# A change to a kernel

A Trainium2 kernel in raw Bass. Each change is traced through the code before it is run; then its result is given, and at the end why.

## The inputs

The reference program's inputs, by name, type and shape:

~~~text
x: float32 [16, 64, 256]
ctx_1024: float32 [16, 1601, 256]
L0_xattn_Wq: float32 [256, 256]
L0_xattn_bq: float32 [256]
L0_xattn_Wk: float32 [256, 256]
L0_xattn_bk: float32 [256]
L0_xattn_Wv: float32 [256, 256]
L0_xattn_bv: float32 [256]
L0_xattn_Wo: float32 [256, 256]
L0_xattn_bo: float32 [256]
L0_xattn_w1: float32 [64, 3]
L0_xattn_b1: float32 [64]
L0_xattn_w2: float32 [64, 64]
L0_xattn_b2: float32 [64]
L0_xattn_w3: float32 [1, 64]
L0_xattn_b3: float32 [1]
L0_attn_ln_g: float32 [256]
L0_attn_ln_b: float32 [256]
L0_attn_mix_w: float32 [256, 1, 3]
L0_attn_mix_b: float32 [256]
L0_attn_Wi: float32 [256, 256]
L0_attn_bi: float32 [256]
L0_attn_Wsin: float32 [256, 64]
L0_attn_bsin: float32 [64]
L0_attn_Wd: float32 [256, 64]
L0_attn_bd: float32 [64]
L0_attn_Wsel: float32 [256, 64]
L0_attn_bsel: float32 [64]
L0_attn_Wso: float32 [64, 256]
L0_attn_bso: float32 [256]
L0_attn_Wg: float32 [256, 256]
L0_attn_bg: float32 [256]
L0_attn_Wout: float32 [256, 256]
L0_attn_bout: float32 [256]
L0_ffn_w_gate: float32 [704, 256]
L0_ffn_w_up: float32 [704, 256]
L0_ffn_w_down: float32 [256, 704]
~~~

## The kernel

This version passes the check below. Parts that the changes do not touch are left out, as marked.

~~~python
from contextlib import ExitStack
import concourse.bass as bass
from concourse import mybir
ALU = mybir.AluOpType
ACT = mybir.ActivationFunctionType
AX = mybir.AxisListType
F32 = mybir.dt.float32
F32R = mybir.dt.float32r
I32 = mybir.dt.int32
P = 128
B = 16
SQ = 64
D = 256
DB = D // P
NTOK = B * SQ
TILES = NTOK // P
H = 16
HD = D // H
SK = 1601
NPAIR = H // 2
PPB = NPAIR // DB
QT4 = H // 4
RT = P // PPB
CH = [(0, 400), (400, 400), (800, 400), (1200, 401)]
NCH = len(CH)
CW = max(w for _, w in CH)
KTILES = (SK + P - 1) // P
KLAST = SK - (KTILES - 1) * P
KEVEN = KLAST + KLAST % 2
GW = 4 * P
S1U = NCH * NPAIR
VU = (KTILES + 1) // 2
S2U = VU * PPB
DH = 64
SD = 64
FF = 704
FT = (FF + P - 1) // P
FLAST = FF - (FT - 1) * P
FC = FF // 2
QB = 16
EPS = 1e-5
NPR = 5
VR = D + D // 2
NKF = 2
LOG_T_MAX = 2.302585092994046
LOG_T_MIN = -LOG_T_MAX
STEPS = S1U
HALF = P // 2
def before(u):
    return (u - 3, 0) if u >= 3 else ((S1U - 3, S1U - 2, S1U - 1)[(u + 1) % 3], 1)
def unit1(u):
    return u // NPAIR, S1_P[u]
PJ_PLAN = [(1, ("k", 4, 0)), (3, ("v", 4, 0)), (5, ("k", 5, 0)), (9, ("v", 5, 0)), (11, ("k", 6, 0)),
           (12, ("v", 6, 0)), (13, ("m",)), (17, ("k", 0, 1)), (19, ("v", 0, 1)), (21, ("k", 1, 1)), (23, ("v", 1, 1)),
           (25, ("k", 2, 1)), (27, ("v", 2, 1)), (29, ("k", 3, 1)), (31, ("v", 3, 1))]
N_M = sum(w[0] == "m" for _, w in PJ_PLAN)
N_OLD = sum(w[0] != "m" and w[-1] == 0 for _, w in PJ_PLAN)
N_NEW = len(PJ_PLAN) - N_M - N_OLD
CTX_AT = {1: (5, 0), 9: (6, 0), 11: (0, 1), 15: (1, 1), 20: (2, 1), 24: (3, 1), 28: (4, 1)}
UNTIL = [(lo + w - 1) // (2 * P) for lo, w in CH]
S2_IDLE = (38, 39)
S2_AT = [s for s in range(14, 14 + S2U + 2) if s not in S2_IDLE]
S1_P = [0, 1, 2, 3, 4, 5, 6, 7, 2, 3, 0, 1, 4, 5, 6, 7] + 2 * list(range(NPAIR))
STATS_AT = [1, 3, 8, 10]
MLP_AT = {5: 0, 6: 1, 7: 2}
N_MLP = len(MLP_AT)
W_AT, GELU_AT, C_AT = 2, 5, 9
FIN_AT = [14, 15]
QUERIES_AT = 22
COL = {}
for _n, _w in [("bq", 2), ("bk", 2), ("bv", 2), ("b1", 1), ("b2", 1), ("b3", 1), ("ln_g", 2), ("ln_b", 2),
               ("mix_w", 6), ("mix_b", 2), ("bi", 2), ("bsin", 1), ("bd", 1), ("bsel", 1), ("bso", 2), ("bg", 2)]:
    COL[_n] = sum(w for _, w in COL.values()), _w
NCOL = sum(w for _, w in COL.values())
NCST = 4
QN, QN_HEAD = 10, 6
WQ_CALLS = 6
WT_USES = 9
TL_USES = 15
NCONST, NLATE = 5 + 2 + 16, 8
SC_DIFF, SC_SUMS, SC_VAR, SC_CLIP, SC_N = 2, 7, 15, 16, 22
FIN_PV, FIN_RCP, FIN_N = 4, 6, 8
SETUP_KV = 6 * DB
SETUP_HALVES = SETUP_KV + 4
SETUP_MV = SETUP_LN = SETUP_HALVES + 2 * TILES
SETUP_ALL = SETUP_LN + TILES + DB + 3 + 3
WQ_SLOT = {0: {6: 0, 12: 1, 18: 2, 24: 3}, 1: {10: 4, 16: 5}}
W_SLOT = {1: {12: 0, 14: 1, 16: 2, 18: 3, 21: 4, 24: 5}, 2: {12: 6, 14: 7, 16: 8}}
T_AT = {"wo": 20, "h_t": 26, "state": 29, "u": 31, "g": 33, "y": 42, "out": 44, "x_t": 51, "gate0": 53, "up0": 55,
        "gate1": 57, "up1": 60, "h_t0": 75, "h_t1": 77, "down": 78}
LN_AT = [22, 24, 46]
X1_AT, Z_AT = 25, 43
QUANT_AT = {LN_AT[2] + 1: (0, range(0, 4), range(0, 5)), LN_AT[2] + 2: (0, range(5, 7), range(5, 10)),
            T_AT["up1"] + 2: (1, range(0, 2), range(0, 2)), T_AT["up1"] + 3: (1, range(2, 4), range(2, 5)),
            68: (1, range(5, 7), range(5, 10))}
QUANT_POOL_AT = {LN_AT[2] + 1: (0, range(4, 5)), LN_AT[2] + 2: (0, range(7, 10)), T_AT["up1"] + 3: (1, range(4, 5)),
                 68: (1, range(7, 10))}
TD_STEPS = ["x1a", "bn2", "ag2", "xin", "bn3", "ag3", "h0", "c1g0", "c1g1", "c2g0", "c2g1", "c3g0", "c3g1", "dec",
            "dec2", "drive", "selh", "zero", "scan", "ss", "gg", "y0", "y1", "x2a", "bn4", "ag4", "xn4", "gate0", "up0",
            "gate1", "up1", "outs"]
TD = {n: i for i, n in enumerate(TD_STEPS)}
TD_N = len(TD_STEPS)
TA_STEPS = ["ht0", "ht1", "xst", "dec", "sel", "u0", "u1", "g0", "g1", "xq", "th0", "th1", "hq0", "hq1"]
TA = {n: i for i, n in enumerate(TA_STEPS)}
TA_N = len(TA_STEPS)
TG_STEPS = ["xt", "var2", "rstd2", "var3", "rstd3", "x1", "base", "zm", "zt", "var4", "rstd4"]
TG = {n: i for i, n in enumerate(TG_STEPS)}
TG_N = len(TG_STEPS)
class Slot:
    def __init__(self, it, r, b=None, back=0):
        self.it, self.r, self.b, self.back = it, r, b, back
        self.first = 1 if b is None else 0
        self.par = r % 2
        self.tail = b is None or 3 <= b <= B + 2
        self.last = None
        if back == 0 and r == 1 and (b is None or 5 <= b <= B + 3):
            self.last = Slot(it, r, b, 1)
    def lin(self, k, c=0):
        return self.it * (2 * k) + (2 * k * self.first + k * self.r + c)
    def tile(self, k, c=0):
        return self.it * k + (c - k + k * self.first - k * self.back)
    def prev(self):
        if self.b is None:
            return Slot(self.it, self.r - 1)
        return Slot((self.b - 2) // 2, 1 + (self.b - 2) % 2, self.b - 1)
    def unit(self, step, lag):
        return (self, step - lag) if step >= lag else (self.prev(), STEPS + step - lag)
    def second(self, step, lag):
        at, s = (step - lag, self)
        if at < S2_AT[0]:
            at, s = STEPS + at, self.prev()
        return s, (S2_AT.index(at) if at in S2_AT else S2U)
    def td(self, name):
        return self.tile(TD_N, 1 if name is None else TD[name] + 2)
    def ta(self, name):
        return self.tile(TA_N, TA[name] + 1)
    def tg(self, name):
        return self.tile(TG_N, TG[name] + 1)
    def quant_alone(self):
        return self.b is not None and self.b >= B + 2
    def tl(self, use):
        return self.tile(TL_USES, use + 1)
    def qc(self, call):
        return self.tile(2 * QN, QN * (WQ_CALLS + call + 1))
    def q32(self, off):
        return self.it * 128 + 128 * ((self.r + off) // 2 + 1 + self.first)
    def context_at(self, step):
        return step in CTX_AT and self.has(*((-1, B - 2) if CTX_AT[step][1] else (0, B - 1)))
    def place(self, w, off):
        return (self.par + off + w) % NKF
    def has(self, lo, hi):
        return self.b is None or lo <= self.b <= hi
    def pj(self, n):
        if self.b is None:
            return self.lin(N_M + N_OLD + N_NEW, N_NEW + N_OLD + N_NEW - (N_M + N_OLD + N_NEW) + n)
        full = N_M + N_OLD + N_NEW
        if self.b == -1:
            return n
        if self.b == 0:
            return N_NEW + n
        if self.b <= B - 1:
            return N_NEW + N_OLD + N_NEW + full * (self.b - 1) + n
        return N_NEW + N_OLD + N_NEW + full * (B - 2) + N_M + N_OLD + n
    def after(self, what):
        return next(use + 1 for _, use, w in self.plan() if w == what)
    def plan(self):
        got = []
        for step, what in PJ_PLAN:
            if what[0] == "m":
                ok = self.has(1, B)
            elif what[-1] == 0:
                ok = self.has(0, B - 1)
            else:
                ok = self.has(-1, B - 2)
            if ok:
                got.append((step, self.pj(len(got)), what))
        return got
def need(eng, sem, value):
    if isinstance(value, int) and value <= 0:
        return
    eng.wait_ge(sem, value)
def run(eng, slot):
    for b in (-1, 0, 1, 2, 3, 4):
        slot(Slot((b - 1) // 2, 1 + (b - 1) % 2, b))
    with eng.bass.Fori(1, B // 2 - 2, engines=(eng.engine,), hint_back_edge=True) as it:
        slot(Slot(it, 1))
        slot(Slot(it, 2))
    for b in range(B - 1, B + 4):
        slot(Slot((b - 1) // 2, 1 + (b - 1) % 2, b))
def build(nc, t, q_dram, out):
    ctx = ExitStack()
    with ctx:
        def sb(name, shape, dt=F32):
            return ctx.enter_context(nc.sbuf_tensor(name, shape, dt))
        def ps(name):
            return ctx.enter_context(nc.psum_tensor(name, [P, 512], F32))
        def sem(name):
            return ctx.enter_context(nc.semaphore(name))
# ... lines 199 to 222 left out
        cr = sb("cr", [P, NKF, 2, DB, 2 * P], F32R)
        kt = [sb(f"kt{i}", [P, DB, SK + 2]) for i in range(2)]
        vt = [sb(f"vt{i}", [P, KTILES * VR]) for i in range(2)]
        xs = xn = vt[1][:, 0:TILES * D].rearrange("p (a b) -> p a b", b=D)
        xnt = kt[1][:, :, 0:NTOK]
        def vblocks(i):
            return vt[i][:, :].rearrange("p (k n) -> p k n", n=3 * HD)
        def vhead(i, k, m, g, r, j):
            at = VR * k + 3 * HD * (4 * g + 2 * (r // 2) + j) + HD * (r % 2)
            return vt[i][0:m, at:at + 2 * HD]
        qbd = [sb(f"qbd{i}", [P, DB, P]) for i in range(2)]
        q2bd = [sb(f"q2bd{i}", [P, DB, P]) for i in range(2)]
# ... lines 235 to 262 left out
        def part(n):
            taken[0] += n
            return late[:, taken[0] - n:taken[0]]
# ... lines 266 to 279 left out
        pvp = ps("pvp")
        pjp = ps("pjp")
        tlp = ps("tlp")
        kv_in, x_in, consts_in = (sem(n) for n in ("kv_in", "x_in", "consts_in"))
# ... lines 284 to 295 left out
        s1_full, s1_max, s1_exp, s1_sum = (sem(n) for n in ("s1_full", "s1_max", "s1_exp", "s1_sum"))
        pj_full, pj_free = sem("pj_full"), sem("pj_free")
        ks_part, ks_ready = sem("ks_part"), sem("ks_ready")
        mlp_full, mlp_free = sem("mlp_full"), sem("mlp_free")
# ... lines 300 to 311 left out
        def col(name, k=0, n=P):
            return cols[0:n, COL[name][0] + k:COL[name][0] + k + 1]
# ... lines 314 to 318 left out
            def wide(x):
                return x.unsqueeze(2).to_broadcast([P, nb, QB])
# ... lines 321 to 345 left out
        def blocks16(v):
            return v.rearrange("p (a b) -> p a b", b=QB)
        def hidden_rows(call):
            v = (xn4, hb)[call]
            return blocks16(v[:, :]), v.shape[1] // QB
        def weight_rows(call):
            if call < 4:
                v = (gate_raw, up_raw)[call // 2][:, 3 * (call % 2):3 * (call % 2) + 3, :].rearrange("p a b -> p (a b)")
            else:
                v = down_raw[:, call - 4, :]
            return blocks16(v), v.shape[1] // QB, QN * call
        block = ctx.enter_context(nc.Block())
        def bank_of(s, what):
            return tlp if s.b == -1 and what[0] == "v" else pjp
        def span(start, size):
            return slice(start, start + size) if isinstance(start, int) else bass.ds(start, size)
        @block.sync
        def _(sp):
            def rowblocks(name):
                return t[name].rearrange("(c p) n -> p c n", p=P)
            def load_context(w, batch):
                lo = 2 * P * w
                n = min(2 * P, SK - lo)
                sp.dma_start(stage[:, w, :, 0:n], t["ctx"][batch, :, lo:lo + n]
                             .rearrange("a (c p) k -> p (a c) k", p=P)).then_inc(ctx_in[w], 16)
# ... lines 371 to 389 left out
            for q in range(8):
# ... lines 391 to 393 left out
                sp.dma_start(wo[rows_, :, :], order[g, i, a, :, :, :]).then_inc(consts_in, 16)
                sp.dma_start(bvs[rows_, :, :], bias[i, a, :, :, lo:lo + DB]).then_inc(consts_in, 16)
            sp.wait_ge(setup_act, 8)
            sp.dma_start(q_dram.rearrange("(g p) n -> p g n", p=P), qt).then_inc(q_out, 16)
            sp.wait_ge(q_out, 16)
            def load_queries(par, start):
                src = q_dram[:, span(start, SQ)].rearrange("(g r d) n -> r d g n", g=DB, d=HD)
                for r in range(2 * PPB):
                    i = r % 2
                    sp.dma_start(qbd[par][HD * r:HD * r + HD, :, SQ * i:SQ * i + SQ], src[r, :, :, :]
                                 ).then_inc(q_in[par], 16)
            sp.wait_ge(q_zero, 1)
            load_queries(0, 0)
            def slot(s):
                if s.tail and s.r == 1:
# ... lines 409 to 411 left out
                    sp.dma_start(xt[:, :], t["x"][span(s.tile(P), P), :]).then_inc(xt_in, 16)
# ... lines 413 to 421 left out
                if s.last:
                    need(sp, td, s.last.td("outs"))
                    sp.dma_start(out[span(s.last.tile(P), P), :], outs[:, :]).then_inc(out_done, 16)
# ... lines 425 to 437 left out
        def _(pe):
            pe.wait_ge(setup, SETUP_KV)
            def queries():
                pe.wait_ge(x_in, 16 * 4)
                banks = [s1p[0], s1p[1], s1p[2], s2p[0]]
                for k in range(4):
                    g, half = k % 2, k // 2
                    pe.wait_ge(setup, SETUP_LN + 4 * (half + 1))
                    for j in range(4):
                        mm = nc.tensor.transpose(banks[k][:, P * j:P * j + P], xn[:, 4 * half + j, P * g:P * g + P],
                                                 ident[:, :])
                    mm.then_inc(setup_pe, 1)
                for k in range(4):
                    g, half = k % 2, k // 2
                    pe.wait_ge(setup_act, 4)
                    for d in range(DB):
                        mm = nc.tensor.matmul(banks[k][:, :], wq[:, d, P * g:P * g + P],
                                              xnt[:, d, 512 * half:512 * half + 512], start=(d == 0), stop=(d == DB - 1))
                    mm.then_inc(setup_pe, 1)
                pe.wait_ge(setup_act, 8)
                pe.wait_ge(consts_in, 16 * NCONST)
                pe.wait_ge(setup, SETUP_ALL)
            def project(s, use, what):
                if what[0] == "m":
                    need(pe, s2_exp, s.lin(S2U, -S2U))
                    need(pe, sc, s.lin(SC_N, 0))
                    for g in range(DB):
                        mm = nc.tensor.matmul(s2p[1][:, P * g:P * g + P], sx[:, g, :], ident[:, :], start=True, stop=True)
                    mm.then_inc(pj_full, 1)
                    return
                need(pe, pj_free, use - 1 if s.b == -1 else use)
                _, w, off = what
                bank = bank_of(s, what)
                need(pe, ctx_lo, s.lin(VU, VU * off + w + 1))
                parts = [(0, 0, 0), (0, 0, 1), (0, 1, 0), (0, 1, 1), (1, 0, 0), (1, 0, 1)]
                c = cr[:, s.place(w, off), :, :, :]
                if what[0] == "k":
                    n = 2 * P if w < VU - 1 else KEVEN
                    for g in range(DB):
                        for cp, wp, d in parts:
                            mm = nc.tensor.matmul(bank[:, 2 * P * g:2 * P * g + n], wkv[:, 0, wp, d, P * g:P * g + P],
                                                  c[:, cp, d, 0:n], start=(cp + wp + d == 0),
                                                  stop=((cp, d) == (1, 1)))
                else:
                    for j in range(min(2, KTILES - 2 * w)):
                        m = P if 2 * w + j < KTILES - 1 else KLAST
                        for cp, wp, d in parts:
                            mm = nc.tensor.matmul(bank[0:m, D * j:D * j + D], c[:, cp, d, P * j:P * j + m],
                                                  wkv[:, 1, wp, d, :], start=(cp + wp + d == 0),
                                                  stop=((cp, d) == (1, 1)))
                mm.then_inc(pj_full, 1)
            def temperature(s, n):
                need(pe, mlp_free, s.lin(N_MLP, n - N_MLP))
# ... lines 491 to 522 left out
            def unit2(v):
                k = 2 * (v // PPB)
                return k, (S1_P[S2_AT[v] % STEPS] + 2) % PPB, [min(P, SK - P * (k + i)) for i in range(min(2, KTILES - k))]
            def scores2(s, units):
# ... lines 527 to 536 left out
                for i in range(len(unit2(units[0])[2])):
                    for g in range(DB):
                        for v in units:
# ... lines 540 to 543 left out
                            mm = nc.tensor.matmul(s2p[v % 2][0:ms[i], at:at + P],
                                                  kt[1 - s.par][rows, g, lo:lo + ms[i]], q2bd[1 - s.par][rows, g, :],
                                                  start=False, stop=True, skip_group_check=True)
                            if i == len(ms) - 1 and g == DB - 1:
                                mm.then_inc(s2_full, 1)
            def values(s, v):
                k, r, ms = unit2(v)
                if v == 0:
                    need(pe, vt_ones, 2)
                    need(pe, fin_c, s.lin(FIN_N, FIN_PV - 2 * FIN_N))
                need(pe, s2_exp, s.lin(S2U, v + 1 - S2U))
                for i in range(len(ms)):
                    for g in range(DB):
                        for j in range(2):
                            q = 2 * g + j
                            at = P * (DB * i + g) + SQ * j
                            mm = nc.tensor.matmul(pvp[32 * q:32 * q + 32, SQ * r:SQ * r + SQ],
                                                  vhead(1 - s.par, k + i, ms[i], g, r, j),
                                                  pring[0:ms[i], v % NPR, at:at + SQ],
                                                  start=(v == 0 and i == 0), stop=(k + i == KTILES - 1),
                                                  skip_group_check=True)
# ... lines 565 to 588 left out
            def tail(s, pos, now):
                def blocks(w, rhs):
                    for g in range(DB):
                        for d in range(DB):
                            last = nc.tensor.matmul(tlp[:, P * g:P * g + P], w[:, d, P * g:P * g + P], rhs[:, d, :],
                                                    start=(d == 0), stop=(d == DB - 1))
                    return last
                if pos == T_AT["wo"]:
                    need(pe, fin_c, s.lin(FIN_N, -FIN_N))
                    pe.wait_ge(wt_out, WT_USES)
                    need(pe, td, s.td(None))
                    if s.has(1, B):
                        need(pe, mlp_free, s.lin(N_MLP, 0))
                    for g in range(DB):
# ... lines 603 to 621 left out
                elif pos == T_AT["y"]:
                    need(pe, td, s.td("ss"))
                    if now.has(1, B):
                        need(pe, mlp_free, now.lin(N_MLP, 0))
                    else:
# ... lines 627 to 654 left out
                elif pos in (T_AT["h_t0"], T_AT["h_t1"]):
                    c = 0 if pos == T_AT["h_t0"] else 1
                    if c == 0:
                        need(pe, qc, s.qc(1))
                        if now.has(1, B):
                            need(pe, mlp_free, now.lin(N_MLP, 0))
                    else:
# ... lines 662 to 675 left out
            def slot(s):
                plan = {step: (use, what) for step, use, what in s.plan()}
                for step in range(STEPS):
                    if s.b == -1 and step == QUERIES_AT:
                        queries()
                    if step % 2 == 0:
                        if s.has(0, B - 1):
                            scores(s, step)
                            scores(s, step + 1)
                        s_, v = s.second(step, 0)
                        if s_.has(1, B) and v < S2U:
                            scores2(s_, (v, v + 1))
                        if step in MLP_AT and s.has(1, B):
                            temperature(s, MLP_AT[step])
                        s_, v = s.second(step, 2)
                        if s_.has(1, B) and v < S2U:
                            values(s_, v)
                            values(s_, v + 1)
                    if step in plan:
                        project(s, *plan[step])
                    if step % 2 == 1 and step in MLP_AT and s.has(1, B):
                        temperature(s, MLP_AT[step])
                    if s.b in W_SLOT and step in W_SLOT[s.b]:
                        weights(s, W_SLOT[s.b][step])
                    if s.last:
                        tail(s.last, step + 2 * STEPS, s)
                    if s.tail:
                        tail(s, step + STEPS * (s.r - 1), s)
            run(pe, slot)
        @block.scalar
        def _(act):
            def queries():
                banks = [s1p[0], s1p[1], s1p[2], s2p[0]]
                for k in range(4):
                    g, half = k % 2, k // 2
                    act.wait_ge(setup_pe, k + 1)
                    nc.scalar.activation(xnt[:, g, 512 * half:512 * half + 512], banks[k][:, :],
                                         ACT.Identity).then_inc(setup_act, 1)
                act.wait_ge(setup, SETUP_HALVES)
                for k in range(4):
                    g, half = k % 2, k // 2
                    act.wait_ge(setup_pe, 4 + k + 1)
                    nc.scalar.activation(qt[:, g, 512 * half:512 * half + 512], banks[k][:, :], ACT.Identity,
                                         bias=halves[:, 4 + g:5 + g], scale=0.25).then_inc(setup_act, 1)
            def project(s, use, what):
                need(act, pj_full, use + 1)
                if what[0] == "v":
                    _, w, off = what
                    n = PPB * min(2, KTILES - 2 * w)
                    m = P if w < VU - 1 else KLAST
                    bank = bank_of(s, what)
                    nc.scalar.activation(
                        vblocks((s.par + off) % 2)[0:m, 4 * PPB * w:4 * PPB * w + 2 * n, :]
                        .rearrange("p k (a e) -> p k a e", a=3)[:, :, 0::2, :],
                        bank[0:m, 0:n * 4 * HD].rearrange("p (k a e) -> p k a e", a=2, e=HD),
                        ACT.Identity).then_inc(pj_free, 1)
                    return
                if what[0] == "m":
                    nc.scalar.activation(shrow[:, :, :].rearrange("p a b -> p (a b)"), s2p[1][:, 0:DB * P],
                                         ACT.Identity).then_inc(pj_free, 1)
                    return
                _, w, off = what
                m = 2 * P if w < VU - 1 else KLAST
                lo = 2 * P * w
                nc.scalar.activation(kt[(s.par + off) % 2][:, :, lo:lo + m],
                                     pjp[:, :].rearrange("p (g k) -> p g k", g=DB)[:, :, 0:m],
                                     ACT.Identity).then_inc(pj_free, 1)
            def gelu(s, n):
                need(act, mlp_full, s.lin(N_MLP, n + 1 - N_MLP))
                nc.scalar.activation(hid[:, n, :], tlp[0:DH, 0:H], ACT.Gelu,
                                     bias=col("b1" if n == 0 else "b2", 0, DH)).then_inc(mlp_free, 1)
            def split_context(s, w, off):
                need(act, ctx_in[w], s.lin(16, 16 * off + 16))
                if w < NKF:
                    need(act, pj_full, s.after(("v", VU + w - NKF, 0)) if s.has(0, B) else 0)
                elif ("v", w - NKF, off) in [what for _, _, what in s.plan()]:
                    need(act, pj_full, s.after(("v", w - NKF, off)))
                else:
                    need(act, pj_full, s.prev().after(("v", w - NKF, 1)))
                n = 2 * P if w < VU - 1 else KEVEN
                nc.scalar.activation(cr[:, s.place(w, off), 0, :, 0:n], stage[:, w, :, 0:n],
                                     ACT.Identity).then_inc(ctx_hi, 1)
            def exp1(s, u):
                c, p = unit1(u)
                w = CH[c][1]
                need(act, s1_max, s.lin(S1U, u + 1))
                was, back = before(u)
                need(act, s1_sum, s.lin(S1U, was + 1 - S1U * back))
                nc.scalar.activation(ering[:, u % 3, 0:w], s1p[u % 3][:, 0:w], ACT.Exp,
                                     bias=negm[s.par][:, p, c:c + 1]).then_inc(s1_exp, 1)
            def exp2(s, v):
                k = v // PPB
                m, n = (P, GW) if k < VU - 1 else (KLAST, GW // 2)
                need(act, s2_full, s.lin(S2U, v + 1 - S2U))
                last = v - NPR if v >= NPR else S2U - 1 - (S2U - 1 - v) % NPR - S2U
                need(act, pv_done, s.lin(S2U, last + 1 - S2U))
                nc.scalar.activation(pring[0:m, v % NPR, 0:n], s2p[v % 2][0:m, 0:n], ACT.Exp).then_inc(s2_exp, 1)
            def weights(use):
                act.wait_ge(wt_full, use + 1)
                if use < 6:
                    dst = (gate_t, up_t)[use // 3]
                    lo = 2 * P * (use % 3)
                    w = min(2 * P, FF - lo)
                    nc.scalar.activation(dst[:, :, lo:lo + w],
                                         tlp[:, :].rearrange("p (d n) -> p d n", d=DB)[:, :, 0:w],
                                         ACT.Identity).then_inc(wt_out, 1)
# ... lines 782 to 789 left out
            def tail(s, pos, now):
                if pos == T_AT["h_t"] + 1:
                    need(act, tl_full, s.tl(1))
                    for g in range(DB):
                        nc.scalar.activation(ht[:, g, :, 1:SQ + 1],
                                             tlp[:, P * g:P * g + P].rearrange("p (b n) -> p b n", b=2), ACT.Identity,
                                             bias=col("ln_b", g), scale=col("ln_g", g)).then_inc(ta, 1)
                elif pos == T_AT["state"] + 1:
                    need(act, tl_full, s.tl(2))
                    for k, (b, sc_) in enumerate(((col("bsin", 0, SD), 1.0), (halves[0:SD, 0:1], 0.5),
                                                  (halves[0:SD, 1:2], 0.5))):
                        nc.scalar.activation(sdt[:, k, :], tlp[0:SD, P * k:P * k + P], ACT.Tanh, bias=b,
                                             scale=sc_).then_inc(ta, 1)
                elif pos == T_AT["u"] + 1:
                    need(act, tl_full, s.tl(3))
                    for g in range(DB):
                        nc.scalar.activation(ut[:, g, :], tlp[:, P * g:P * g + P], ACT.Tanh,
                                             bias=col("bi", g)).then_inc(ta, 1)
                elif pos == T_AT["g"] + 1:
                    need(act, tl_full, s.tl(4))
                    for g in range(DB):
                        nc.scalar.activation(gt[:, g, :], tlp[:, P * g:P * g + P], ACT.Tanh,
                                             bias=halves[:, 2 + g:3 + g], scale=0.5).then_inc(ta, 1)
                elif pos == T_AT["x_t"] + 1:
                    need(act, tl_full, s.tl(7))
                    nc.scalar.activation(xqt[:, :, :].rearrange("p a b -> p (a b)"), tlp[:, 0:D],
                                         ACT.Identity).then_inc(ta, 1)
                elif pos in (T_AT["gate0"] + 1, T_AT["gate1"] + 1):
                    c = 0 if pos == T_AT["gate0"] + 1 else 1
                    need(act, tl_full, s.tl(8 + 2 * c))
                    nc.scalar.activation(th[:, :], tlp[:, 0:FC], ACT.Tanh, scale=0.5).then_inc(ta, 1)
                elif pos == T_AT["h_t0"] + 1:
                    need(act, tl_full, s.tl(12))
                    nc.scalar.activation(hqt[:, 0:4, :].rearrange("p a b -> p (a b)"), tlp[:, :],
                                         ACT.Identity).then_inc(ta, 1)
                elif pos == T_AT["h_t1"] + 1:
                    need(act, tl_full, s.tl(13))
                    nc.scalar.activation(hqt[:, 4, :], tlp[:, 0:P], ACT.Identity)
                    nc.scalar.activation(hqt[0:FLAST, 5, :], tlp[0:FLAST, P:2 * P], ACT.Identity).then_inc(ta, 1)
            def slot(s):
                plan = {step: (use, what) for step, use, what in s.plan()}
                for step in range(STEPS):
                    if s.has(1, B) and step == GELU_AT + 1:
                        gelu(s, 1)
                    if s.has(1, B) and step == C_AT:
                        need(act, sc, s.lin(SC_N, SC_CLIP - SC_N))
                        nc.scalar.activation(lt[:, 2, :], lt[:, 1, :], ACT.Exp, scale=-1.0).then_inc(c_ready, 1)
                    s_, v = s.second(step, 1)
                    if s_.has(1, B) and v < S2U:
                        exp2(s_, v)
                    s_, u = s.unit(step, 1)
                    if s_.has(0, B - 1):
                        exp1(s_, u)
                    if s.has(1, B) and step == W_AT:
                        need(act, sc, s.lin(SC_N, SC_DIFF - SC_N))
                        nc.scalar.activation(st[:, 1, :, :], st[:, 0, :, :], ACT.Exp).then_inc(w_ready, 1)
                    s_, at = s.unit(step, 1)
                    uses = {step_: (use, what) for step_, use, what in s_.plan()}
                    if at in uses:
                        project(s_, *uses[at])
                    if s.b == -1 and step == QUERIES_AT:
                        queries()
                    if s.context_at(step):
                        split_context(s, *CTX_AT[step])
                    if s.b in W_SLOT and step - 1 in W_SLOT[s.b]:
                        weights(W_SLOT[s.b][step - 1])
                    if s.last:
                        tail(s.last, step + 2 * STEPS, s)
                    if s.tail:
                        tail(s, step + STEPS * (s.r - 1), s)
                    if s.has(1, B) and step == GELU_AT:
                        gelu(s, 0)
            run(act, slot)
        @block.gpsimd
        def _(pool):
            nc.gpsimd.memset(powh[:, :], -0.5)
            nc.gpsimd.memset(epst[:, :], EPS).then_inc(setup_pool, 1)
            pool.wait_ge(setup_pool, 1)
            pool.wait_ge(setup, SETUP_MV)
            nc.gpsimd.tensor_tensor(rstd[:, :], mv[:, :, 1], epst[:, :], ALU.add).then_inc(setup_pool, 1)
            pool.wait_ge(setup_pool, 2)
            nc.gpsimd.tensor_tensor(rstd[:, :], rstd[:, :], powh[:, :], ALU.pow).then_inc(setup_pool, 1)
            def divide(s):
                need(pool, fin_c, s.lin(FIN_N, FIN_RCP - 2 * FIN_N))
                nc.gpsimd.tensor_tensor(fin[:, 1, :, :], fin[:, 1, :, :], fin[:, 2, :, :], ALU.mult).then_inc(fin_c, 1)
                need(pool, fin_c, s.lin(FIN_N, FIN_RCP + 1 - 2 * FIN_N))
                bv = bvp[:, :].unsqueeze(2).to_broadcast([P, DB, SQ])
                nc.gpsimd.tensor_tensor(attnt[:, :, SQ * s.par:SQ * s.par + SQ], fin[:, 1, :, :], bv,
                                        ALU.add).then_inc(fin_c, 1)
            def tail(s, pos):
                if pos == 0:
                    need(pool, xt_in, s.tile(16, 16))
                    need(pool, out_done, 16)
                    nc.gpsimd.tensor_tensor(xt[:, :], xt[:, :], rows[:, 0, :], ALU.add).then_inc(tg, 1)
                if pos in LN_AT:
                    n = LN_AT.index(pos)
                    need(pool, td, s.td(("ag2", "ag3", "ag4")[n]))
                    nc.gpsimd.tensor_tensor(rstd[:, n:n + 1], mv[:, n, 1:2], epst[:, 0:1], ALU.add).then_inc(tg, 1)
                    need(pool, tg, s.tg(("var2", "var3", "var4")[n]))
                    nc.gpsimd.tensor_tensor(rstd[:, n:n + 1], rstd[:, n:n + 1], powh[:, 0:1], ALU.pow).then_inc(tg, 1)
                if pos == X1_AT:
                    need(pool, td, s.td("xin"))
                    nc.gpsimd.tensor_tensor(x1[:, :], x1[:, :], xin[:, :], ALU.add).then_inc(tg, 1)
                    need(pool, tg, s.tg("x1"))
                    nc.gpsimd.tensor_tensor(x1[:, :], x1[:, :], rows[:, 1, :], ALU.add).then_inc(tg, 1)
                if pos == Z_AT:
                    need(pool, td, s.td("y1"))
                    nc.gpsimd.tensor_tensor(zt[:, :, :], zt[:, :, :], gt[:, :, :], ALU.mult).then_inc(tg, 1)
                    need(pool, tg, s.tg("zm"))
                    nc.gpsimd.tensor_tensor(zt[:, :, :], zt[:, :, :], ut[:, :, :], ALU.add).then_inc(tg, 1)
                if pos in QUANT_POOL_AT and not s.quant_alone():
                    call, ops = QUANT_POOL_AT[pos]
                    quantize(pool, nc.gpsimd, *hidden_rows(call), s.tile(2 * QN, QN * (WQ_CALLS + call)), ops)
            def key_sums(s, use, what):
                _, w, off = what
                m = 2 * P if w < VU - 1 else KLAST
                k = kt[(s.par + off) % 2]
                was = k[:, :, 0:m] if w == 1 else ksum[:, :, 0:m]
                need(pool, pj_free, use + 1)
                need(pool, ks_part, s.lin(VU - 1, (VU - 1) * off + w - 1))
                if w == 1:
                    need(pool, ks_ready, s.lin(1, off))
                nc.gpsimd.tensor_tensor(ksum[:, :, 0:m], was, k[:, :, 2 * P * w:2 * P * w + m],
                                        ALU.add).then_inc(ks_part, 1)
            def slot(s):
                for step in range(STEPS):
                    s_, at = s.unit(step, 2)
                    for at_, use, what in s_.plan():
                        if at_ == at and what[0] == "k" and what[1] > 0:
                            key_sums(s_, use, what)
                    if s.context_at(step - 1):
                        w, off = CTX_AT[step - 1]
                        need(pool, ctx_hi, s.lin(VU, VU * off + w + 1))
                        c = cr[:, s.place(w, off), :, :, :]
                        n = 2 * P if w < VU - 1 else KEVEN
                        nc.gpsimd.tensor_tensor(c[:, 1, :, 0:n], stage[:, w, :, 0:n],
                                                c[:, 0, :, 0:n].bitcast(F32), ALU.subtract).then_inc(ctx_lo, 1)
                    for first, call in WQ_SLOT.get(s.b, {}).items():
                        if 0 < step - first <= (QN - QN_HEAD) // 2:
                            op = QN_HEAD + 2 * (step - first - 1)
                            quantize(pool, nc.gpsimd, *weight_rows(call), range(op, op + 2))
                    if s.has(2, B + 1) and step == FIN_AT[1]:
                        divide(s)
                    if s.last:
                        tail(s.last, step + 2 * STEPS)
                    if s.tail:
                        tail(s, step + STEPS * (s.r - 1))
            run(pool, slot)
        @block.vector
        def _(dve):
            class Chain:
                def __init__(self, sem_, base):
                    self.sem, self.base, self.n = sem_, base, 0
                def __call__(self, ins, wait=True):
                    ins.then_inc(self.sem, 1)
                    self.n += 1
                    if wait:
                        dve.wait_ge(self.sem, self.base + self.n)
# ... lines 948 to 955 left out
            for i, w in enumerate((wk, wv)):
                for d in range(DB):
                    hi, lo, raw = wkv[:, i, 0, d, :], wkv[:, i, 1, d, :], w[:, d, :]
                    if i == 0:
                        c(nc.vector.tensor_copy(hi, raw))
                        c(nc.vector.tensor_tensor(lo, raw, hi.bitcast(F32), ALU.subtract), False)
                    else:
                        for a in range(2):
                            h_, l_ = (x.rearrange("p (k i a e) -> p k i a e", k=H // 4, i=2, a=2)[:, :, :, a, :]
                                      for x in (hi, lo))
                            r_ = raw.rearrange("p (k a i e) -> p k a i e", k=H // 4, a=2, i=2)[:, :, a, :, :]
                            c(nc.vector.tensor_copy(h_, r_))
# ... lines 968 to 995 left out
            for i in range(2):
                c(nc.vector.tensor_copy(kt[i][:, :, SK + 1], bk), False)
            assert c.n == SETUP_ALL
            dve.wait_ge(setup, c.n)
            def weights(call):
                if call == 0:
                    dve.wait_ge(late_in, 16 * NLATE)
                else:
                    dve.wait_ge(qc, QN * call)
                quantize(dve, nc.vector, *weight_rows(call), range(QN_HEAD))
            def maxima(s, u):
                ch, p = unit1(u)
                w = CH[ch][1]
                need(dve, s1_full, s.lin(S1U, u + 1))
                if ch == NCH - 1:
                    nc.vector.tensor_copy(feat[s.par][:, 0:2, p], s1p[u % 3][:, w:w + 2])
                nc.vector.tensor_reduce(negm[s.par][:, p, ch:ch + 1], s1p[u % 3][:, 0:w], AX.X, ALU.max,
                                        negate=True).then_inc(s1_max, 1)
            def sums(s, u):
                ch, p = unit1(u)
                need(dve, s1_exp, s.lin(S1U, u + 1))
                nc.vector.bn_stats(est[:, p, ch, :], ering[:, u % 3, 0:CH[ch][1]]).then_inc(s1_sum, 1)
            def statistics(s, part):
                par = 1 - s.par
                f, nm = feat[par], negm[par]
                count, mean, dev = (est[:, :, :, k::3] for k in range(3))
                def wide(x):
                    return x.unsqueeze(2).to_broadcast([P, NPAIR, NCH])
# ... lines 1024 to 1051 left out
                                                     in1=r8[:, 2, :], op0=ALU.mult, op1=ALU.mult))
                    for i in range(2):
                        c(nc.vector.tensor_scalar(fm[:, 2, i, :], r8[:, 4, :], -1.0 / (SK * (SK - 1)), cst[:, i:i + 1],
                                                  ALU.add, ALU.mult), False)
                    assert SC_SUMS + c.n == SC_VAR
                elif part == 2:
                    need(dve, mlp_full, s.lin(N_MLP, 3 - N_MLP))
                    nc.vector.tensor_scalar(lt[:, 0, :], tlp[:, 0:H], col("b3"), LOG_T_MAX, ALU.add,
                                            ALU.min).then_inc(mlp_free, 1)
                    need(dve, mlp_free, s.lin(N_MLP, 3 - N_MLP))
                    c = Chain(sc, s.lin(SC_N, SC_VAR - SC_N))
                    c(nc.vector.tensor_scalar(lt[:, 1, :], lt[:, 0, :], LOG_T_MIN, None, ALU.max), False)
                    assert SC_VAR + c.n == SC_CLIP
                elif part == 3:
                    c = Chain(sc, s.lin(SC_N, SC_CLIP - SC_N))
                    need(dve, c_ready, s.lin(1, 0))
                    it_ = lt[:, 2, :]
                    c(nc.vector.tensor_tensor(hm[:, :, :], it_.unsqueeze(1).to_broadcast([P, DB, H]),
                                              hmask[:, :, :],
                                              ALU.mult), False)
                    c(nc.vector.tensor_scalar(r8[:, 0, :], lt[:, 2, 0:NPAIR], cst[:, 0:1], None, ALU.mult))
                    c(nc.vector.tensor_reduce(ccol[:, :], hm[:, :, :], AX.X, ALU.add), False)
                    c(nc.vector.scalar_tensor_tensor(out=r8[:, 1, :], in0=lt[:, 2, NPAIR:H], scalar=cst[:, 1:2],
                                                     in1=r8[:, 0, :], op0=ALU.mult, op1=ALU.add))
                    c(nc.vector.scalar_tensor_tensor(
                        out=sx[:, :, 0::RT], in0=f[:, 3, :].rearrange("p (g r) -> p g r", g=DB), scalar=2.0,
                        in1=r8[:, 1, :].rearrange("p (g r) -> p g r", g=DB), op0=ALU.mult, op1=ALU.mult), False)
                    need(dve, s2_full, s.lin(S2U, -2 * S2U))
                    c(nc.vector.scalar_tensor_tensor(out=q2bd[par][:, :, :], in0=qbd[par][:, :, :], scalar=2.0,
                                                     in1=ccol[:, :].unsqueeze(2).to_broadcast([P, DB, P]),
                                                     op0=ALU.mult, op1=ALU.mult), False)
                    assert SC_CLIP + c.n == SC_N
            def key_column(s, what):
                need(dve, ks_part, s.lin(VU - 1, (VU - 1) * (what[-1] + 1)))
                nc.vector.tensor_reduce(kt[(s.par + what[-1]) % 2][:, :, SK], ksum[:, :, :], AX.X,
                                        ALU.add).then_inc(ks_ready, 1)
            def finish(s, part):
                if part == 1:
                    return divide(s)
                need(dve, fin_c, s.lin(FIN_N, -2 * FIN_N))
                c = Chain(fin_c, s.lin(FIN_N, -2 * FIN_N))
                pv = pvp[:, 0:2 * P].rearrange("p (g i q) -> p g i q", g=DB, i=2)
                need(dve, pv_done, s.lin(S2U, -S2U))
                c(nc.vector.tensor_scalar(fin[:, 0, :, :], pv[:, :, 1, :], cst[:, 2:3], None, ALU.mult), False)
                c(nc.vector.tensor_scalar(fin[:, 1, :, :], pv[:, :, 0, :], cst[:, 2:3], None, ALU.mult))
                c(nc.vector.scalar_tensor_tensor(out=fin[:, 0, :, :], in0=pv[:, :, 0, :], scalar=cst[:, 3:4],
                                                 in1=fin[:, 0, :, :], op0=ALU.mult, op1=ALU.add), False)
                c(nc.vector.scalar_tensor_tensor(out=fin[:, 1, :, :], in0=pv[:, :, 1, :], scalar=cst[:, 3:4],
                                                 in1=fin[:, 1, :, :], op0=ALU.mult, op1=ALU.add))
                assert c.n == FIN_PV
            def divide(s):
                c = Chain(fin_c, s.lin(FIN_N, FIN_PV - 2 * FIN_N))
                c(nc.vector.stream_shuffle(fin[:, 2, :, :], fin[:, 0, :, :], [(r + HD) % 32 for r in range(32)]))
                c(nc.vector.reciprocal(fin[:, 2, :, :], fin[:, 2, :, :]), False)
                assert FIN_PV + c.n == FIN_RCP
            def tail(s, pos, now):
                def chain(first):
                    return Chain(td, s.tile(TD_N, TD[first] + 1))
                if pos == T_AT["wo"] + 1:
                    need(dve, tl_full, s.tl(0))
                    c = chain("x1a")
                    need(dve, tg, s.tg("xt"))
                    c(nc.vector.tensor_tensor(x1[:, :], tlp[:, 0:D], xt[:, :], ALU.add))
                    c(nc.vector.bn_stats(bns[:, 0, :], x1[:, :]))
                    nc.vector.memset(idle[:, :], 0.0)
                    c(nc.vector.bn_aggr(mv[:, 0, :], bns[:, 0, :]), False)
                elif pos == LN_AT[0] + 1:
                    need(dve, tg, s.tg("rstd2"))
                    need(dve, td, s.td("ag2"))
                    c = chain("xin")
                    c(nc.vector.tensor_scalar(xin[:, :], x1[:, :], mv[:, 0, 0:1], rstd[:, 0:1], ALU.subtract, ALU.mult))
                    c(nc.vector.bn_stats(bns[:, 1, :], xin[:, :]))
                    nc.vector.memset(idle[:, :], 0.0)
                    c(nc.vector.bn_aggr(mv[:, 1, :], bns[:, 1, :]), False)
                elif pos == LN_AT[1] + 1:
                    need(dve, tg, s.tg("rstd3"))
                    need(dve, td, s.td("ag3"))
                    need(dve, out_done, s.tile(16, 16))
# ... lines 1130 to 1185 left out
                    k = 0 if pos == T_AT["gate0"] + 2 else 1
                    need(dve, ta, s.ta(("th0", "th1")[k]))
                    c = chain(("gate0", "gate1")[k])
                    c(nc.vector.scalar_tensor_tensor(out=hb[:, FC * k:FC * k + FC], in0=th[:, :], scalar=1.0,
                                                     in1=tlp[:, 0:FC], op0=ALU.add, op1=ALU.mult))
                elif pos in (T_AT["up0"] + 1, T_AT["up1"] + 1):
                    k = 0 if pos == T_AT["up0"] + 1 else 1
                    need(dve, tl_full, s.tl(9 + 2 * k))
                    c = chain(("up0", "up1")[k])
                    h_ = hb[:, FC * k:FC * k + FC]
                    c(nc.vector.scalar_tensor_tensor(out=h_, in0=h_, scalar=0.5, in1=tlp[:, 0:FC], op0=ALU.mult,
                                                     op1=ALU.mult))
                elif pos == T_AT["down"] + 1:
                    need(dve, tl_full, s.tl(14))
                    c = chain("outs")
                    c(nc.vector.tensor_tensor(outs[:, :], tlp[:, 0:D], x2[:, :], ALU.add), False)
                if pos in QUANT_AT:
                    call, ops, alone = QUANT_AT[pos]
                    if s.quant_alone():
                        ops = alone
                    if ops[0] == 0:
                        need(dve, td, s.td(("xn4", "up1")[call]))
                    quantize(dve, nc.vector, *hidden_rows(call), s.tile(2 * QN, QN * (WQ_CALLS + call)), ops)
            def slot(s):
                if s.b == -1:
                    dve.wait_ge(setup_pe, 8)
                    for i in range(2):
                        nc.vector.memset(vblocks(i)[:, :, HD:2 * HD], 1.0).then_inc(vt_ones, 1)
                for step in range(STEPS):
                    if s.has(0, B - 1):
                        maxima(s, step)
                    s_, u = s.unit(step, 2)
                    if s_.has(0, B - 1):
                        sums(s_, u)
                    if s.has(1, B) and step in STATS_AT:
                        statistics(s, STATS_AT.index(step))
                    s_, at = s.unit(step, 4)
                    for at_, use, what in s_.plan():
                        if at_ == at and what[0:2] == ("k", VU - 1):
                            key_column(s_, what)
                    if s.has(2, B + 1) and step in FIN_AT:
                        finish(s, FIN_AT.index(step))
                    if s.b in WQ_SLOT and step in WQ_SLOT[s.b]:
                        weights(WQ_SLOT[s.b][step])
                    if s.last:
                        tail(s.last, step + 2 * STEPS, s)
                    if s.tail:
                        tail(s, step + STEPS * (s.r - 1), s)
                if s.b == 2:
                    dve.wait_ge(wt_out, WT_USES)
                    nc.vector.memset(ht[:, :, :, :], 0.0).then_inc(ht_zero, 1)
                    dve.wait_ge(ht_zero, 1)
            run(dve, slot)
def kernel(**inputs):
    import numpy as np
    import concourse.bacc as bacc
    from concourse.bass_utils import run_bass_kernel_spmd
    arrays = layout(inputs, np)
    nc = bacc.Bacc("TRN2", target_bir_lowering=False, num_devices=1)
    t = {n: nc.dram_tensor(f"in_{n}", a.shape, mybir.dt.from_np(a.dtype), kind="ExternalInput").ap()
         for n, a in arrays.items()}
    q_dram = nc.dram_tensor("q_dram", (D, NTOK), F32, kind="Internal").ap()
    out = nc.dram_tensor("out_y", (NTOK, D), F32, kind="ExternalOutput").ap()
    build(nc, t, q_dram, out)
    r = run_bass_kernel_spmd(nc, [{f"in_{n}": a for n, a in arrays.items()}], core_ids=[0])
    return r.results[0]["out_y"].reshape(B, SQ, D)
def layout(inputs, np):
    v = {n: np.asarray(a) for n, a in inputs.items()}
    x_, a_ = "L0_xattn_", "L0_attn_"
    def c(a):
        return np.ascontiguousarray(a)
    def column(a):
        a = a.reshape(-1)
        if a.size == 1:
            return np.broadcast_to(a.reshape(1, 1), (P, 1))
        if a.size < P:
            return np.concatenate([a, np.zeros(P - a.size, a.dtype)]).reshape(P, 1)
        return a.reshape(-1, P).T
# ... lines 1264 to 1294 left out
~~~

## The check

Each version is built for the chip and then run in the instruction-level simulator with its race detector on. The run must end, and the outputs must be finite and agree with the reference within bounds. A version can fail by a data race, a semaphore race, a deadlock, NaN or inf, wrong values, a read of memory that it has not written, or a refusal by the build. The simulator fills memory that was never written with NaN and refuses most reads of bytes that still belong to an earlier tile.

## Change 1, to the kernel above

~~~diff
--- before.py
+++ after.py
@@ -50,7 +50,7 @@
     return (u - 3, 0) if u >= 3 else ((S1U - 3, S1U - 2, S1U - 1)[(u + 1) % 3], 1)
 def unit1(u):
     return u // NPAIR, S1_P[u]
-PJ_PLAN = [(1, ("k", 4, 0)), (3, ("v", 4, 0)), (5, ("k", 5, 0)), (9, ("v", 5, 0)), (11, ("k", 6, 0)),
+PJ_PLAN = [(1, ("k", 4, 0)), (3, ("v", 4, 0)), (5, ("k", 5, 0)), (7, ("v", 5, 0)), (11, ("k", 6, 0)),
            (12, ("v", 6, 0)), (13, ("m",)), (17, ("k", 0, 1)), (19, ("v", 0, 1)), (21, ("k", 1, 1)), (23, ("v", 1, 1)),
            (25, ("k", 2, 1)), (27, ("v", 2, 1)), (29, ("k", 3, 1)), (31, ("v", 3, 1))]
 N_M = sum(w[0] == "m" for _, w in PJ_PLAN)
@@ -60,7 +60,9 @@
 UNTIL = [(lo + w - 1) // (2 * P) for lo, w in CH]
 S2_IDLE = (38, 39)
 S2_AT = [s for s in range(14, 14 + S2U + 2) if s not in S2_IDLE]
+S2_EARLY = S2_AT.index(STEPS + 5)
 S1_P = [0, 1, 2, 3, 4, 5, 6, 7, 2, 3, 0, 1, 4, 5, 6, 7] + 2 * list(range(NPAIR))
+COPY_DVE = ("k", 5, 0)
 STATS_AT = [1, 3, 8, 10]
 MLP_AT = {5: 0, 6: 1, 7: 2}
 N_MLP = len(MLP_AT)
@@ -835,7 +837,7 @@
                         need(act, sc, s.lin(SC_N, SC_CLIP - SC_N))
                         nc.scalar.activation(lt[:, 2, :], lt[:, 1, :], ACT.Exp, scale=-1.0).then_inc(c_ready, 1)
                     s_, v = s.second(step, 1)
-                    if s_.has(1, B) and v < S2U:
+                    if s_.has(1, B) and v < S2U and v != S2_EARLY:
                         exp2(s_, v)
                     s_, u = s.unit(step, 1)
                     if s_.has(0, B - 1):
@@ -845,7 +847,7 @@
                         nc.scalar.activation(st[:, 1, :, :], st[:, 0, :, :], ACT.Exp).then_inc(w_ready, 1)
                     s_, at = s.unit(step, 1)
                     uses = {step_: (use, what) for step_, use, what in s_.plan()}
-                    if at in uses:
+                    if at in uses and uses[at][1] != COPY_DVE:
                         project(s_, *uses[at])
                     if s.b == -1 and step == QUERIES_AT:
                         queries()
@@ -858,6 +860,8 @@
                     if s.tail:
                         tail(s, step + STEPS * (s.r - 1), s)
                     if s.has(1, B) and step == GELU_AT:
+                        if s.prev().has(1, B):
+                            exp2(s.prev(), S2_EARLY)
                         gelu(s, 0)
             run(act, slot)
         @block.gpsimd
@@ -1085,6 +1089,12 @@
                 need(dve, ks_part, s.lin(VU - 1, (VU - 1) * (what[-1] + 1)))
                 nc.vector.tensor_reduce(kt[(s.par + what[-1]) % 2][:, :, SK], ksum[:, :, :], AX.X,
                                         ALU.add).then_inc(ks_ready, 1)
+            def key_copy(s, use, what):
+                _, w, off = what
+                lo = 2 * P * w
+                need(dve, pj_full, use + 1)
+                nc.vector.tensor_copy(kt[(s.par + off) % 2][:, :, lo:lo + 2 * P],
+                                      pjp[:, :].rearrange("p (g k) -> p g k", g=DB)).then_inc(pj_free, 1)
             def finish(s, part):
                 if part == 1:
                     return divide(s)
@@ -1219,6 +1229,10 @@
                         sums(s_, u)
                     if s.has(1, B) and step in STATS_AT:
                         statistics(s, STATS_AT.index(step))
+                    s_, at = s.unit(step, 1)
+                    for at_, use, what in s_.plan():
+                        if at_ == at and what == COPY_DVE:
+                            key_copy(s_, use, what)
                     s_, at = s.unit(step, 4)
                     for at_, use, what in s_.plan():
                         if at_ == at and what[0:2] == ("k", VU - 1):
~~~

### Trace

1. The hunks, in order.
   - `PJ_PLAN`: `("v", 5, 0)` moves from step 9 to step 7 (`pjp`, `cr`, `vt`, `pj_full`, `pj_free`).
   - `S2_EARLY` names one unit of the second pass, and `COPY_DVE = ("k", 5, 0)` names one copy.
   - The scalar slot skips `exp2` for `S2_EARLY` in its usual place (`s2p`, `pring`, `s2_exp`).
   - The scalar slot skips `project` for `COPY_DVE` (`pjp`, `kt`, `pj_free`).
   - At `GELU_AT` it adds `exp2(s.prev(), S2_EARLY)` under two guards.
   - The vector engine gains `key_copy` (`pjp` to `kt`, waits `pj_full`, increments `pj_free`).
   - The vector slot calls it through `s.unit(step, 1)`, before `key_column`.

2. Constants. NCH = 4 and NPAIR = 8, so S1U = STEPS = 32. KTILES = 13, VU = 7, PPB = 4, S2U = 28. `S2_AT` is 14..37 and 40..43, which is 24 + 4 = 28 entries. `S2_AT.index(37)` is 23, so `S2_EARLY` = 23, the last unit of window 5. The index exists, so the build line succeeds.

3. Is v5 at step 7 too early for `vt`? In slot b the copy writes `vt[s.par]`, window 5. The second pass of slot b-1 reads `vt[1 - s.par]` under its own parity, which is the same buffer. Its window 5 units are 20..23. `values(22)` and `values(23)` run on PE at step 6 (at = 4, mapped to 36, index 22). The v5 projection follows on PE at step 7, and its copy waits on `pj_full`. The Trainium skill's PSUM page says matmuls start and complete in program order, so the old reads are over before that increment. Closed for `vt`.

4. Is the context ready and kept for v5? `need(pe, ctx_lo, ...)` in `project` still guards it, and window 5 is split at step 1. Window 6 is split at step 9 behind `pj_full` for `("v", 4, 0)`, with its place computed modulo `NKF`. Nothing there depends on step 9 for v5, because `after` and `pj` count positions and the order of the list is unchanged.

5. Does `key_copy` write `kt` while the old window 5 is still read? `scores2` of units 22 and 23 is issued at PE step 4, and the k5 projection at PE step 5. `need(dve, pj_full, use + 1)` puts the copy after both, by matmul order.

6. Is `pj_free` safe with two engines incrementing it? In slots 0..15, where `("k", 5, 0)` occurs, PE has `need(pe, pj_free, use)` for each `k` and `v` projection, so such a projection `use` starts only after every earlier copy. Around k5 that gives v4 (scalar), k5 (vector), v5 (scalar), each gated by the one before. No two of those increments are outstanding together, and the single bank `pjp` has no second engine in it. Slot -1, with its looser `use - 1`, never plans this item.

7. Is the new copy legal and complete? Its source is `pjp` viewed as [128, 2, 256] fp32 and its destination is `kt[...][:, :, 1280:1536]`, the same shape in SBUF. It is one PSUM input on VectorE, which the skill allows. Window 5 is not the last, so m = 256 matches the removed scalar branch. `key_sums` waits on `pj_free >= use + 1`, which still covers it. The bodies of `scores` and `scores2` are partly left out, so their waits are not judged.

8. Can the moved copy stall the engines in a middle slot? The vector engine at step 6 waits for scores of step 6, for `exp1(4)` from scalar step 5, then for k5 from PE step 5. PE step 7 then waits for that copy. Scalar step 5 now also waits for unit 23 of `s2_full`, issued at PE step 4, and for `pv_done` of unit 18. Unit 18 sits at position 32, so `values(18)` runs at PE step 2. All of these lie earlier, so no cycle shows on the printed lines.

9. Is unit 23 issued exactly once for every slot that owns second-pass units? The removed place used `s_.has(1, B)` on the owning slot, so owners are b = 1..16. The new place needs `s.has(1, B)` on the current slot and `s.prev().has(1, B)`. At s.b = 1 the owner is 0, which has no units, and nothing is issued: correct. At s.b = 2 the owner is 1. In the loop b is None, both guards hold, and one call is issued per slot. At s.b = 16 the owner is 15. So owners 1..15 are served.

10. What of owner 16? Its late units run in slot 17, which exists because `for b in range(B - 1, B + 4)` covers 15..19. In slot 17 `s.has(1, B)` asks 17 <= 16, which is false, so the new call is not reached. At step 6, `s.second(6, 1)` gives (slot 16, 23), and `v != S2_EARLY` drops it too. Owner 16 loses its `exp2(23)` altogether.

11. What waits on it? PE in slot 17 at step 4 issues `scores2` for (22, 23), and at step 6 `values(s_, 22)` and `values(s_, 23)`. The latter has `need(pe, s2_exp, s.lin(S2U, v + 1 - S2U))`. Slot 16 is `Slot(7, 2, 16)`: 7·56 + 56 - 4 = 444. The increments by then are 15·28 = 420 from owners 1..15 and 23 from units 0..22, so 443.

12. Can a later `exp2` supply the missing increment? The next is unit 24, on scalar at step 9, behind `s2_full` for unit 24. Those scores belong to position 40, PE step 8, after the blocked `values(23)` on the same PE queue. PE waits for scalar and scalar waits for PE. No other printed instruction increments `s2_exp`.

13. Forecast. The PSUM handover to the vector engine and the earlier v5 projection hold on the printed lines. The lost unit 23 of the last owner is certain on every schedule: PE should stop in slot 17 at 443 of 444, with scalar stuck behind it. The expected failure is a deadlock near the end of the run.

Verdict before the run: it deadlocks (chance of passing: 2 in 100).

### Result

The version deadlocked.

~~~text
DeadlockException: Deadlock detected!
simulate(): machine quiescent with 59 timeline(s) still parked — deadlock:
  core 0 I-11955: parked on SemWait { wait: SyncWait { sync_type: semaphore, id: 138, ant_name: Some("pv_done"), wait_mode: sem_ge_imm, wait_value: Some(448), wait_reg: None }, receive_overhead_ns: 7 }
  core 0 I-474: parked on SemWait { wait: SyncWait { sync_type: semaphore, id: 145, ant_name: Some("td"), wait_mode: sem_ge_imm, wait_value: Some(225), wait_reg: None }, receive_overhead_ns: 0 }
  core 0 I-6482: parked on SemWait { wait: SyncWait { sync_type: semaphore, id: 137, ant_name: Some("s2_exp"), wait_mode: sem_ge_imm, wait_value: Some(444), wait_reg: None }, receive_overhead_ns: 29 }
[cut]
~~~

## Trying a fix

Step 10 found it: in slot 17 both places skip `exp2` of unit 23. The parked wait for `s2_exp` 444 is step 11's `values(23)`, with 443 supplied; `pv_done` 448 needs all 28 units of 16 owners. The owner's guard must stand alone. The message is cut.

~~~diff
--- before.py
+++ after.py
@@ -860,7 +860,7 @@
                     if s.tail:
                         tail(s, step + STEPS * (s.r - 1), s)
+                    if step == GELU_AT and s.prev().has(1, B):
+                        exp2(s.prev(), S2_EARLY)
                     if s.has(1, B) and step == GELU_AT:
-                        if s.prev().has(1, B):
-                            exp2(s.prev(), S2_EARLY)
                         gelu(s, 0)
             run(act, slot)
~~~

Owners 1 to 16 now each issue unit 23 once, after unit 22 and before unit 24. In slot 17 its scores come from PE step 4 and its `pring` place from `values(18)` at PE step 2, so no cycle arises. Slots 1 and 18 issue nothing, and `gelu` keeps its guard. A race at the vector copy or at a left-out wait could still show, though the printed waits order these accesses. Chance of passing: 92 in 100.

The patched version passed the check.

The run confirms that every unit 23 is now supplied and that the check finds no second fault behind the deadlock; the patched version was not run on a chip. The patch cures the fault: it adds one activation in slot 17, puts no wait anywhere else, and gives up nothing of the change. The printed code shows no other place to mend. The line that increments `pv_done` is left out, so its count in the cause is likely, not proven. The waits inside `scores` and `scores2` are left out too.

## Why change 1 failed

A wait needs as many increments as it names, and this rule comes from the code. Before the change the usual place tested the owning slot through `s_.has(1, B) and v < S2U`, so an owner's late units were served in whatever slot they ran. A chip would hang as well (not run); the Trainium skill's page on debugging hangs lists unsatisfiable semaphore waits as a cause.

The trace in hindsight. The forecast before change 1 was right. Steps 9 to 12 decided it, and they hold.

Step 7 left the waits inside `scores` and `scores2` unjudged because those bodies are partly left out. Step 8 claimed no cycle only on the printed lines. The patched version keeps `key_copy` and `v5` at step 7 and passed, so in the simulator neither the `pj_free` handover nor the reordered copy stalls or races. That settles nothing about the chip.

To carry over. When a call that serves the previous slot's work is moved under a guard, check whether the guard tests the owner or the current slot, and count increments for the last owner, whose tail runs in a slot beyond the guard's range.
